# A change to a kernel

A Trainium2 kernel in raw Bass. Each change is traced through the code before it is run; then its result is given, and at the end why.

## The inputs

The reference program's inputs, by name, type and shape:

~~~text
L0_attn_hidden_states: float32 [8, 512, 128]
L0_attn_W_in: float32 [128, 256]
L0_attn_W_xproj: float32 [128, 40]
L0_attn_W_dt: float32 [8, 128]
L0_attn_b_dt: float32 [128]
L0_attn_A_log: float32 [128, 16]
L0_attn_D: float32 [128]
L0_attn_W_out: float32 [256, 128]
L0_attn_K_x: float32 [128, 1, 4]
L0_attn_b_x: float32 [128]
L0_attn_K_z: float32 [128, 1, 4]
L0_attn_b_z: float32 [128]
L0_ffn_router_w: float32 [16, 128]
L0_ffn_bias: float32 [16]
L0_ffn_gate_w: float32 [16, 128, 128]
L0_ffn_up_w: float32 [16, 128, 128]
L0_ffn_down_w: float32 [16, 128, 128]
L0_ffn_sh_gate_w: float32 [128, 256]
L0_ffn_sh_up_w: float32 [128, 256]
L0_ffn_sh_down_w: float32 [256, 128]
~~~

## The kernel

This version passes the check below. Parts that the changes do not touch are left out, as marked.

~~~python
import numpy as np
import concourse.bass as bass
from concourse import mybir
from collections import namedtuple
from contextlib import ExitStack
FP32 = mybir.dt.float32
F32R = mybir.dt.float32r
ALU = mybir.AluOpType
ACT = mybir.ActivationFunctionType
AX = mybir.AxisListType
P = 128
D = 128
BATCH, SEQ = 8, 512
TT = SEQ // P
E, NSH = 16, 2
NE = E + NSH
BLOCKS = BATCH * NE
GROUPS, TOP_EXPERTS, TOP_GROUPS = 4, 4, 2
EPG = E // GROUPS
ROUTE_SCALE = 2.5
NS, RANK, TAPS = 16, 8, 4
# ... lines 22 to 24 left out
C_SLOTS = 8
PARTS = 2
PAIRS = NS // 2
ALL_PAIRS = BATCH * PAIRS
RING = 4
# ... lines 30 to 33 left out
def need(eng, sem, n):
    if n > 0:
        eng.wait_ge(sem, n)
class Steps:
    def __init__(self, eng, sem, base):
        self.eng, self.sem, self.base, self.n = eng, sem, base, 0
    def do(self, ins):
        ins.then_inc(self.sem, 1)
        self.n += 1
    def settle(self):
        need(self.eng, self.sem, self.base + self.n)
def program(nc, x_in, w_in, w_xproj, w_dt, b_dt, a_log, d_skip, w_out, k_x, b_x, k_z, b_z,
            router_w, route_bias, gate_w, up_w, down_w, sh_gate_w, sh_up_w, sh_down_w, out):
    ctx = ExitStack()
    with ctx:
        def sb(name, shape, dt=FP32):
            return ctx.enter_context(nc.sbuf_tensor(name, shape, dt))
        x_sb = sb("x_sb", [P, BATCH, TT, D])
        ident = sb("ident", [P, P])
        w_hi = sb("w_hi", [P, NE, 3, P], F32R)
# ... lines 54 to 62 left out
        bank = [ctx.enter_context(nc.psum_tensor(f"bank{n}", [P, 2, SEQ], FP32)) for n in range(4)]
        router_sb = sb("router_sb", [P, E])
        bias_sb = sb("bias_sb", [P, E])
        sel_n_row = sb("sel_n_row", [P, NS])
# ... lines 67 to 78 stand in the diff
        act_lo = sb("act_lo", [P, LAG, SEQ], F32R)
        out_t = sb("out_t", [P, SEQ])
        c_rows = sb("c_rows", [4 * NS, 2, SEQ])
        c_ring = sb("c_ring", [P, C_SLOTS, SEQ])
        c_dram = nc.dram_tensor("c_dram", (2, BATCH, E, SEQ), FP32, kind="Internal").ap()
        c2_dram = nc.dram_tensor("c2_dram", (BATCH, NS, SEQ), FP32, kind="Internal").ap()
        th = sb("th", [P, 2 * TT, E])
        score = sb("score", [P, 2 * TT, E])
        biased = sb("biased", [P, 2 * TT, E])
        pair_sum = sb("pair_sum", [P, 2 * TT * GROUPS, 6])
        g_score = sb("g_score", [P, 2 * TT, GROUPS])
        g_ge = sb("g_ge", [P, 2 * TT, GROUPS, GROUPS])
# ... lines 91 to 93 left out
        masked = sb("masked", [P, 2 * TT, E])
        top8 = sb("top8", [P, 2 * TT, 8])
        above = sb("above", [P, 2 * TT, E])
        tied = sb("tied", [P, 2 * TT, E])
        n_above = sb("n_above", [P, 2 * TT])
        tie_at = sb("tie_at", [P, 2 * TT, E])
        picked = sb("picked", [P, 2 * TT, E])
        total = sb("total", [P, 2 * TT])
        comb = sb("comb", [P, 2 * TT, E])
# ... lines 103 to 128 left out
        setup = Setup(nc, ctx, shared)
        norm = Norm(nc, ctx, shared)
        f1 = Ffn(nc, ctx, shared, 0, setup, norm, c_dram[0], None)
        mamba = Mamba(nc, ctx, shared, setup, norm, c2_dram, f1)
        f2 = Ffn(nc, ctx, shared, 1, setup, norm, c_dram[1], out)
        f1.after, f2.mamba = mamba, mamba
        with nc.Block() as block:
# ... lines 136 to 142 left out
            def _(pool):
# ... lines 144 to 156 left out
                for g, _ in enumerate(f2.pool_blocks(pool)):
                    pass
            @block.scalar
            def _(ae):
# ... lines 161 to 168 stand in the diff
                        setup.act_delta_weight(ae, g - 33, f1.misc)
                    if g in HEAD_ACT:
                        next(head)
                front = f2.act_front_pieces(ae)
                for g, _ in enumerate(mamba.act_pairs(ae)):
                    if g in FRONT_ACT:
                        next(front)
                for _ in front:
                    pass
                tail = mamba.act_tail(ae)
# ... lines 179 to 181 left out
                f2.act_last(ae)
            @block.vector
            def _(dve):
                setup.dve_consts(dve)
# ... lines 186 to 193 stand in the diff
                for g, _ in enumerate(mamba.dve_pairs(dve)):
                    if g == 1:
                        f1.dve_last(dve, mamba.y_acc)
                    for _ in range(FRONT_DVE.get(g, 0)):
# ... lines 198 to 200 left out
                tail = mamba.dve_tail(dve)
                for g, _ in enumerate(f2.dve_blocks(dve)):
                    if g == 1:
                        next(tail)
                f2.dve_last(dve, f2.misc)
            @block.tensor
            def _(pe):
                f1.pe_front(pe)
                head = mamba.pe_head(pe)
                for g, _ in enumerate(f1.pe_blocks(pe)):
                    if g in (33, 34):
                        setup.pe_delta_weight(pe, g - 33, f1)
                    if g in HEAD_PE:
                        next(head)
                mamba.pe_between(pe)
                front = f2.pe_front_pieces(pe)
                for g, _ in enumerate(mamba.pe_pairs(pe)):
                    if g in FRONT_PE:
                        next(front)
# ... lines 220 to 239 stand in the diff
        def sem(name):
            return ctx.enter_context(nc.semaphore(name))
        self.x_loaded = [sem("x_first"), sem("x_second"), sem("x_rest")]
        self.router_loaded, self.bias_loaded, self.small_loaded = (
            sem("router_loaded"), sem("bias_loaded"), sem("small_loaded"))
        self.experts_loaded = [sem(f"experts_loaded{n}") for n in range(len(self.CHUNKS))]
# ... lines 246 to 252 stand in the diff
        m = self.m
        x_sb, stage, x_in = m["x_sb"], m["stage"], m["x_in"]
        def load_x(a, b, done):
            sp.dma_start(x_sb[:, a:b], x_in[a:b].rearrange("b (t p) d -> p b t d", p=P)).then_inc(done, 16)
        load_x(0, 1, self.x_loaded[0])
        sp.dma_start(m["router_sb"][:, :], m["router_w"]).then_inc(self.router_loaded, 16)
        for n, ((a, b), done) in enumerate(zip(self.CHUNKS, self.experts_loaded)):
# ... lines 260 to 265 left out
            for part, src in enumerate(srcs):
                sp.dma_start(stage[:, a:b, part, :], src).then_inc(done, 16)
# ... lines 268 to 280 left out
        for dst, src in small:
            sp.dma_start(dst, src).then_inc(self.small_loaded, 16)
# ... lines 283 to 287 left out
    def pool_first(self, pool):
        nc, m = self.nc, self.m
        nc.gpsimd.memset(m["ident"][:], 0.0).then_inc(self.idents, 1)
# ... lines 291 to 296 left out
        nc.gpsimd.affine_select(out=m["before"][:], in_=m["before"][:], compare_op=ALU.is_gt, fill=0.0, base=0,
                                pattern=[[1, GROUPS], [-1, GROUPS]], channel_multiplier=0).then_inc(self.idents, 1)
# ... lines 299 to 301 left out
        for part in range(PARTS):
            steps.settle()
            steps.do(nc.gpsimd.affine_select(out=row[:], in_=row[:], compare_op=ALU.not_equal, fill=1.0,
                                             base=-part * 2 * NS, pattern=[[-1, NS]], channel_multiplier=1))
# ... lines 306 to 328 stand in the diff
        self.nc.scalar.activation(self.m["w_hi"][:, a:b], self.m["stage"][:, a:b], ACT.Copy
                                  ).then_inc(self.hi_done, 1)
    def act_selector(self, ae):
        m = self.m
        ae.wait_ge(self.selects, self.SELECTS)
        self.nc.scalar.activation(m["sel_n"][:], m["sel_n_row"][:], ACT.Copy).then_inc(self.selector_done, 1)
    def pool_taps(self, pool, n):
# ... lines 336 to 338 left out
        self.nc.gpsimd.tensor_tensor(m["w_tap"][:, h, k, :], m["w_in_sb"][:, h, :], m["taps_row"][:, h, :, k],
                                     ALU.mult).then_inc(self.taps_done, 1)
# ... lines 341 to 352 left out
    def pe_delta_weight(self, pe, step, f1):
        nc, m = self.nc, self.m
        if step == 0:
            self.wait_small(pe)
            f1.onto_misc(pe, self.xp_act, 1)
            nc.tensor.transpose(f1.misc[0:RANK, 0:P], m["w_xp"][:, 0:RANK], m["ident"][:, :]).then_inc(self.xp_pe, 1)
        else:
            f1.onto_misc(pe, self.xp_act, 2)
            nc.tensor.matmul(f1.misc[:, 0:P], m["w_xp_t"][:, :], m["w_dt_sb"][:, :], start=True,
                             stop=True).then_inc(self.xp_pe, 1)
    def act_delta_weight(self, ae, step, misc):
        nc, m = self.nc, self.m
        ae.wait_ge(self.xp_pe, step + 1)
        dst, src = (m["w_xp_t"][:, :], misc[0:RANK, 0:P]) if step == 0 else (m["w_delta"][:, :], misc[:, 0:P])
        nc.scalar.activation(dst, src, ACT.Copy).then_inc(self.xp_act, 1)
# ... lines 368 to 375 left out
class Norm:
    ROW_STEPS = 2 * TT
    def __init__(self, nc, ctx, m):
        self.nc, self.m = nc, m
        def sem(name):
            return ctx.enter_context(nc.semaphore(f"norm_{name}"))
        self.step, self.mv_ready, self.var_ready, self.rstd_ready = (
            sem("step"), sem("mv_ready"), sem("var_ready"), sem("rstd_ready"))
        self.shift_ready, self.xn_ready, self.xt_ready = sem("shift_ready"), sem("xn_ready"), sem("xt_ready")
# ... lines 385 to 395 left out
    def pool_root(self, pool, r, rows):
        nc, m = self.nc, self.m
        q = slice(r % 2, r % 2 + rows)
        pool.wait_ge(self.mv_ready, r + rows)
        need(pool, self.xn_ready, r - 2 + rows)
        nc.gpsimd.tensor_scalar(m["var_eps"][:, q, :], m["mean_var"][:, q, :, 1], EPS, None, ALU.add
                                ).then_inc(self.var_ready, rows)
        pool.wait_ge(self.var_ready, r + rows)
        nc.gpsimd.tensor_tensor(m["rstd"][:, q, :], m["var_eps"][:, q, :], m["minus_half"][:, q, :], ALU.pow
                                ).then_inc(self.rstd_ready, rows)
    def dve_shift(self, dve, r, rows):
        nc, m = self.nc, self.m
        q = slice(r % 2, r % 2 + rows)
        dve.wait_ge(self.rstd_ready, r + rows)
        nc.vector.scalar_tensor_tensor(m["shift"][:, q, :], m["mean_var"][:, q, :, 0], -1.0, m["rstd"][:, q, :],
                                       ALU.mult, ALU.mult).then_inc(self.shift_ready, rows)
    def act_apply(self, ae, r):
# ... lines 413 to 416 left out
        for t in range(TT):
            last = nc.scalar.activation(m["xn"][:, q, t, :], m["x_sb"][:, r % BATCH, t, :], ACT.Identity,
                                        scale=m["rstd"][:, q, t:t + 1], bias=m["shift"][:, q, t:t + 1])
        last.then_inc(self.xn_ready, 1)
    def pe_transpose(self, pe, r, dst):
        nc, m = self.nc, self.m
        pe.wait_ge(self.xn_ready, r + 1)
        for t in range(TT):
            last = nc.tensor.transpose(dst[:, t * P:(t + 1) * P], m["xn"][:, r % 2, t, :], m["ident"][:, :])
        last.then_inc(self.xt_ready, 1)
Prep = namedtuple("Prep", "apply turn copy logits scores route comb_turn comb_copy")
# ... lines 428 to 435 stand in the diff
        bank = m["bank"]
        self.h_bank, self.u_bank, self.s_bank = bank[0], bank[1], bank[2]
        self.acc, self.misc = bank[3][:, 0, :], bank[3][:, 1, :]
        self.misc_reader = None
        self.mamba = self.after = None
        def sem(name):
            return ctx.enter_context(nc.semaphore(f"f{p + 1}_{name}"))
        self.h_ready, self.u_ready, self.sg_ready, self.w_done = (
            sem("h_ready"), sem("u_ready"), sem("sg_ready"), sem("w_done"))
        self.act_ready, self.hi_ready, self.lo_ready, self.down_done = (
            sem("act_ready"), sem("hi_ready"), sem("lo_ready"), sem("down_done"))
        self.acc_read, self.ot_ready, self.x_added = sem("acc_read"), sem("ot_ready"), sem("x_added")
        self.xt_copied, self.logits_ready, self.tanh_ready, self.score_ready = (
            sem("xt_copied"), sem("logits_ready"), sem("tanh_ready"), sem("score_ready"))
        self.x_hi_ready, self.x_lo_ready = sem("x_hi_ready"), sem("x_lo_ready")
        self.comb_ready, self.ct_ready, self.ct_copied, self.ct_stored = (
            sem("comb_ready"), sem("ct_ready"), sem("ct_copied"), sem("ct_stored"))
# ... lines 453 to 458 stand in the diff
                return r, g - at
        return None, None
    def steps_of(self, r):
        return QUICK if self.p == 0 and r == 2 else SLOW
# ... lines 463 to 466 left out
    def load_weights_of_rows(self, sp):
        m = self.m
        rows = None if self.out is None else self.out.rearrange("b (t p) d -> b p t d", p=P)
        def store_row(r):
            sp.wait_ge(self.ct_copied, r + 1)
            sp.dma_start(self.c_dram[r], m["c_rows"][0:E, r % 2, :]).then_inc(self.ct_stored, 16)
# ... lines 473 to 479 stand in the diff
                sp.dma_start(m["c_ring"][:, e % C_SLOTS, :], self.c_dram[r, e].partition_broadcast(P)
                             ).then_inc(self.c_loaded[e % C_SLOTS], 16)
                if e == 4 and r % 2 == 0 and r >= 2:
                    store_row(r + 1)
                if rows is not None and r and e == E - 4:
                    sp.wait_ge(self.x_added, r)
                    sp.dma_start(rows[r - 1], m["x_sb"][:, r - 1]).then_inc(self.stored, 16)
            if r == 0 or r % 2 and r + 1 < BATCH:
                store_row(r + 1)
        if rows is not None:
            sp.wait_ge(self.x_added, BATCH)
            sp.dma_start(rows[BATCH - 1], m["x_sb"][:, BATCH - 1]).then_inc(self.stored, 16)
            sp.wait_ge(self.stored, 16 * BATCH)
    def pool_low_x(self, pool, r):
        m, q = self.m, r % 2
        pool.wait_ge(self.x_hi_ready, r + 1)
        self.nc.gpsimd.tensor_tensor(m["x_lo"][:, q], m["xt"][:, q], m["x_hi"][:, q].bitcast(FP32),
                                     ALU.subtract).then_inc(self.x_lo_ready, 1)
# ... lines 498 to 506 left out
    def pool_blocks(self, pool):
        m = self.m
        for i in range(BATCH):
            for k in range(NE):
                g = i * NE + k
                if self.mamba and g == 0:
                    pool.wait_ge(self.mamba.out_ready, BATCH - 2)
                pool.wait_ge(self.hi_ready, g + 1)
                self.nc.gpsimd.tensor_tensor(m["act_lo"][:, g % LAG], m["act"][:, g % ACTS],
                                             m["act_hi"][:, g % LAG].bitcast(FP32),
                                             ALU.subtract).then_inc(self.lo_ready, 1)
# ... lines 518 to 523 left out
    def act_copy_xt(self, ae, r):
        nc, m = self.nc, self.m
        ae.wait_ge(self.norm.xt_ready, self.first + r + 1)
        need(ae, self.x_lo_ready, r - 1)
        nc.scalar.activation(m["xt"][:, r % 2], self.misc, ACT.Copy).then_inc(self.xt_copied, 1)
    def act_high_x(self, ae, r):
        nc, m = self.nc, self.m
        ae.wait_ge(self.xt_copied, r + 1)
        nc.scalar.activation(m["x_hi"][:, r % 2], m["xt"][:, r % 2], ACT.Copy).then_inc(self.x_hi_ready, 1)
    def act_scores(self, ae, r, rows):
        nc, m = self.nc, self.m
        b, tiles = self.rows_before(r), slice(TT * (r % 2), TT * (r % 2 + rows))
        flat = lambda v: v[:, tiles].rearrange("p t e -> p (t e)")
        ae.wait_ge(self.logits_ready, b + 1)
# ... lines 538 to 544 stand in the diff
        ae.wait_ge(self.ct_ready, r + 1)
        need(ae, self.ct_stored, 16 * (r - 1))
        nc.scalar.activation(m["c_rows"][0:E, r % 2], self.misc[0:E, :], ACT.Copy).then_inc(self.ct_copied, 1)
    def act_read_acc(self, ae, i):
        ae.wait_ge(self.down_done, (i + 1) * NE)
        need(ae, self.ot_ready, i)
        self.nc.scalar.activation(self.m["out_t"][:, :], self.acc, ACT.Copy, scale=0.5).then_inc(self.acc_read, 1)
    def act_front(self, ae):
        norm, setup = self.norm, self.setup
        self.nc.scalar.preload_act_table_set("silu_and_others")
        norm.act_apply(ae, self.first)
        self.act_copy_xt(ae, 0)
        self.act_high_x(ae, 0)
        setup.act_high_parts(ae, 0)
# ... lines 559 to 566 stand in the diff
        yield
        norm.act_apply(ae, self.first + 1)
        yield
        self.act_copy_xt(ae, 0)
        yield
        self.act_copy_xt(ae, 1)
# ... lines 573 to 584 stand in the diff
        if self.p:
            nc.scalar.preload_act_table_set("silu_and_others")
        for i in range(BATCH):
# ... lines 588 to 594 stand in the diff
                else:
                    if self.mamba and g == NSH:
                        ae.wait_ge(self.mamba.y_ready, BATCH)
# ... lines 598 to 615 stand in the diff
                if step in at.apply:
                    norm.act_apply(ae, self.first + r + at.apply.index(step))
                if step in at.copy:
                    self.act_copy_xt(ae, r + at.copy.index(step))
# ... lines 620 to 625 left out
                yield
    def act_last(self, ae):
        self.act_read_acc(ae, BATCH - 1)
    def dve_route(self, dve, r, rows):
# ... lines 630 to 658 stand in the diff
        s.settle()
        s.do(nc.vector.tensor_tensor(g_ge, g_ge, m["before"][:].unsqueeze(1).broadcast_to([P, nt, GROUPS, GROUPS]),
                                     ALU.mult))
        s.settle()
        s.do(nc.vector.tensor_tensor(g_ge, g_ge, g_gt, ALU.max))
        yield
        s.settle()
        s.do(nc.vector.tensor_reduce(g_rank, g_ge.rearrange("p t g h -> p (t g) h"), AX.X, ALU.add))
        s.settle()
        s.do(nc.vector.tensor_scalar(g_in, g_rank, float(TOP_GROUPS), None, ALU.is_lt))
# ... lines 669 to 675 stand in the diff
        s.settle()
        for t in range(nt):
            last = nc.vector.max(top8[:, t, :], masked[:, t, :])
            if t == TT - 1 and nt > TT:
# ... lines 680 to 688 left out
        s.do(nc.vector.tensor_reduce(n_above, above, AX.X, ALU.add))
        s.do(nc.vector.tensor_tensor_scan(flat(tie_at), flat(m["same_tile"][:, 0:nt]), flat(tied), 0.0,
                                          ALU.mult, ALU.add))
        yield
# ... lines 693 to 708 stand in the diff
        s.settle()
# ... lines 710 to 718 stand in the diff
        for r in range(2):
            setup.wait_row(dve, r)
# ... lines 721 to 726 stand in the diff
            pass
    def dve_front_pieces(self, dve):
        norm = self.norm
        for r in range(2):
# ... lines 731 to 736 left out
    def dve_add(self, dve, i, src):
        m = self.m
        dve.wait_ge(self.ot_ready, i + 1)
        self.nc.vector.tensor_tensor(m["x_sb"][:, i], m["x_sb"][:, i], src.rearrange("p (t d) -> p t d", t=TT),
                                     ALU.add).then_inc(self.x_added, 1)
    def dve_last(self, dve, src):
        self.dve_add(dve, BATCH - 1, src)
    def dve_blocks(self, dve):
        nc, m, norm = self.nc, self.m, self.norm
        routing = self.dve_route(dve, 1, 1) if self.p == 0 else None
        for i in range(BATCH):
            for k in range(NE):
                g, e = i * NE + k, k - NSH
# ... lines 750 to 758 stand in the diff
                    dve.wait_ge(self.w_done, w + 1)
                need(dve, self.lo_ready, g - ACTS + 1)
                nc.vector.tensor_tensor(m["act"][:, g % ACTS], m["sg"][:, g % 2], self.u_bank[:, g % 2],
                                        ALU.mult).then_inc(self.act_ready, 1)
# ... lines 763 to 771 stand in the diff
                if step in (1, 2):
                    norm.dve_aggregate(dve, self.first + r + step - 1)
                if step == 4:
                    norm.dve_shift(dve, self.first + r, 2)
                if step is not None:
                    route = self.steps_of(r).route
                    if step == min(route):
                        routing = self.dve_route(dve, r, 2)
# ... lines 780 to 782 left out
    def onto_misc(self, pe, sem, n):
        if self.misc_reader:
            pe.wait_ge(*self.misc_reader)
        self.misc_reader = sem, n
    def pe_transpose_xn(self, pe, r):
        self.onto_misc(pe, self.xt_copied, r + 1)
        self.norm.pe_transpose(pe, self.first + r, self.misc)
    def pe_logits(self, pe, r, rows):
        nc, m = self.nc, self.m
        self.onto_misc(pe, self.tanh_ready, self.rows_before(r) + 1)
        pe.wait_ge(self.xt_copied, r + rows)
        for n in range(rows * TT):
            q, t = (r + n // TT) % 2, n % TT
            last = nc.tensor.matmul(self.misc[:, n * E:(n + 1) * E], m["xt"][:, q, t * P:(t + 1) * P],
                                    m["router_sb"][:, :], start=True, stop=True)
        last.then_inc(self.logits_ready, 1)
    def pe_transpose_comb(self, pe, r):
        nc, m = self.nc, self.m
        self.onto_misc(pe, self.ct_copied, r + 1)
        pe.wait_ge(self.comb_ready, self.rows_before(r) + 1)
        for t in range(TT):
# ... lines 804 to 815 stand in the diff
        first, last = k == 0, k == NE - 1
        nc.tensor.matmul(self.acc, hi, m["act_hi"][:, j % LAG], start=first, stop=False, skip_group_check=True)
        nc.tensor.matmul(self.acc, lo, m["act_hi"][:, j % LAG], start=False, stop=False, skip_group_check=True)
        nc.tensor.matmul(self.acc, hi, m["act_lo"][:, j % LAG], start=False, stop=last,
                         skip_group_check=True).then_inc(self.down_done, 1)
# ... lines 821 to 826 left out
    def pe_product(self, pe, dst, n, g):
# ... lines 828 to 832 left out
        nc.tensor.matmul(dst, m["w_hi"][:, k, n, :], x_hi, start=True, stop=False)
        nc.tensor.matmul(dst, m["w_lo"][:, k, n, :], x_hi, start=False, stop=False)
        if k == 0:
            pe.wait_ge(self.x_lo_ready, i + 1)
        return nc.tensor.matmul(dst, m["w_hi"][:, k, n, :], x_lo, start=False, stop=True)
    def pe_front(self, pe):
        pe.wait_ge(self.setup.idents, 4)
# ... lines 840 to 847 stand in the diff
        self.pe_transpose_xn(pe, 0)
        yield
        self.pe_transpose_xn(pe, 1)
# ... lines 851 to 855 left out
    def pe_blocks(self, pe):
        for i in range(BATCH):
            for k in range(NE):
                g = i * NE + k
                if self.p == 0 and i == 0:
                    self.setup.pe_wait_parts(pe, k)
                if self.mamba and g == 0:
                    pe.wait_ge(self.mamba.scan_done, ALL_PAIRS - 1)
# ... lines 864 to 867 left out
                if self.mamba and g == 0:
                    pe.wait_ge(self.mamba.scan_done, ALL_PAIRS)
                need(pe, self.act_ready, g - 1)
# ... lines 871 to 879 stand in the diff
                    self.pe_transpose_out(pe, i - 1, self.misc)
                r, step = self.step_of(g)
                at = self.steps_of(r)
# ... lines 883 to 894 left out
class Mamba:
# ... lines 896 to 898 left out
    def __init__(self, nc, ctx, m, setup, norm, c_dram, f1):
        self.nc, self.m, self.setup, self.norm, self.c_dram, self.f1 = nc, m, setup, norm, c_dram, f1
        bank = m["bank"]
        self.b_bank = bank[0], bank[1]
        self.y_acc, self.misc = bank[2][:, 0, :], bank[2][:, 1, :]
# ... lines 904 to 909 left out
        sg, act = m["sg"], m["act"]
# ... lines 911 to 916 left out
        def sem(name):
            return ctx.enter_context(nc.semaphore(f"mb_{name}"))
        self.xt_copied, self.conv_x, self.conv_z = sem("xt_copied"), sem("conv_x"), sem("conv_z")
        self.u_gated, self.z_gated, self.raw_copied = sem("u_gated"), sem("z_gated"), sem("raw_copied")
        self.bc_ready, self.dt_ready = sem("bc_ready"), sem("dt_ready")
        self.rows_copied, self.parts_ready, self.c_stored = sem("rows_copied"), sem("parts_ready"), sem("c_stored")
        self.c_loaded = [sem(f"c_loaded{n}") for n in range(RING)]
        self.soft_act, self.soft_mul, self.du_ready = sem("soft_act"), sem("soft_mul"), sem("du_ready")
        self.b_ready, self.decay_ready, self.zeroed = sem("b_ready"), sem("decay_ready"), sem("zeroed")
        self.in_done, self.scan_done, self.mul_done, self.sum_done = (
            sem("in_done"), sem("scan_done"), sem("mul_done"), sem("sum_done"))
# ... lines 928 to 991 left out
                nc.gpsimd.tensor_tensor(self.state(g), self.state(g), m["c_ring"][:, 2 * (n % RING):2 * (n % RING) + 2],
                                        ALU.mult).then_inc(self.mul_done, 1)
                yield
    def act_copy_xt(self, ae, r, src):
        ae.wait_ge(self.norm.xt_ready, BATCH + r + 1)
        need(ae, self.conv_z, r)
        self.nc.scalar.activation(self.m["x_pad"][:, 1:SEQ + 1], src, ACT.Copy).then_inc(self.xt_copied, 1)
    def act_raw(self, ae, r, h, src):
        ae.wait_ge(self.conv_z if h else self.conv_x, r + 1)
        dst = self.z_rows[r] if h else self.m["u"][:, r]
# ... lines 1002 to 1030 left out
    def act_soft(self, ae, r, src, then=None):
# ... lines 1032 to 1036 left out
        s.do(nc.scalar.activation(absolute, src, ACT.Abs, bias=m["b_dt_sb"][:, 0:1]))
        s.do(nc.scalar.activation(relu, src, ACT.Relu, bias=m["b_dt_sb"][:, 0:1]))
# ... lines 1039 to 1041 left out
        s.do(nc.scalar.activation(e, absolute, ACT.Exp, scale=-1.0))
# ... lines 1043 to 1053 left out
        for n, factor in enumerate(factors):
            scale = LOG1P_SCALE if n == len(factors) - 1 else 1.0
            s.do(nc.scalar.activation(factor, factor, ACT.Identity, scale=scale,
                                      bias=m["log_consts"][:, 2 * n + 1:2 * n + 2]))
        assert s.n == self.ACT_SOFT
        yield
    def act_decays(self, ae, g):
# ... lines 1061 to 1067 left out
        for s in range(2):
            nc.scalar.activation(self.decay[:, g % RING, s, 1:SEQ], m["delta"][:, i % 2, 1:SEQ], ACT.Exp,
                                 scale=m["a_neg"][:, 2 * n + s:2 * n + s + 1]).then_inc(self.decay_ready, 1)
    def act_copy_y(self, ae, i):
        ae.wait_ge(self.sum_done, (i + 1) * PAIRS)
        need(ae, self.out_ready, i)
        self.nc.scalar.activation(self.m["y_sb"][:, :], self.y_acc, ACT.Copy).then_inc(self.y_ready, 1)
    def act_head(self, ae):
        misc = self.f1.misc
# ... lines 1077 to 1105 left out
    def act_pairs(self, ae):
        self.setup.nc.scalar.preload_act_table_set("exp_and_others")
        ae.wait_ge(self.setup.a_step, 3)
# ... lines 1109 to 1112 left out
        for i in range(BATCH):
            softening = self.act_soft(ae, i + 1, self.front[:, 1, :])
            for n in range(PAIRS):
                g = i * PAIRS + n
                if g + 2 < ALL_PAIRS:
                    self.act_decays(ae, g + 2)
# ... lines 1119 to 1128 stand in the diff
                    self.act_copy_xt(ae, i + 3, self.misc)
                if n == 7 and i + 2 < BATCH:
                    self.act_gelus(ae, i + 2)
                yield
# ... lines 1133 to 1135 left out
    def dve_head(self, dve):
# ... lines 1137 to 1139 left out
        nc.vector.memset(self.decay[:, 0:RING - 1, :, 0:1], 0.0).then_inc(self.zeroed, 1)
# ... lines 1141 to 1167 left out
        nc.vector.tensor_tensor(m["du"][:, 0], m["delta"][:, 0], m["u"][:, 0], ALU.mult).then_inc(self.du_ready, 1)
        nc.vector.memset(self.decay[:, RING - 1, :, 0:1], 0.0).then_inc(self.zeroed, 1)
        yield
    def dve_input(self, dve, g):
# ... lines 1172 to 1177 left out
        nc.vector.tensor_tensor(b, m["du"][:, i % 2].unsqueeze(1).broadcast_to([P, 2, SEQ]), b,
                                ALU.mult).then_inc(self.in_done, 1)
    def dve_add(self, dve, i):
        m = self.m
        dve.wait_ge(self.out_ready, i + 1)
        self.nc.vector.tensor_tensor(m["x_sb"][:, i], m["x_sb"][:, i], self.misc.rearrange("p (t d) -> p t d", t=TT),
                                     ALU.add).then_inc(self.x_added, 1)
    def dve_pairs(self, dve):
        nc, norm = self.nc, self.norm
        flat = lambda v: v.rearrange("p s l -> p (s l)")
        self.dve_input(dve, 0)
        for i in range(BATCH):
            for n in range(PAIRS):
                g = i * PAIRS + n
# ... lines 1192 to 1197 stand in the diff
                if g + 1 < ALL_PAIRS:
                    self.dve_input(dve, g + 1)
                if i % 2 and i + 3 < BATCH:
                    if n in (0, 1):
# ... lines 1202 to 1249 left out
            last = self.nc.tensor.matmul(self.y_acc, self.m["ident"][:, :], self.state(g).rearrange(
                "p s l -> p s l")[:, s, :], start=False, stop=(n == PAIRS - 1 and s == 1), skip_group_check=True)
# ... lines 1252 to 1269 left out
    def pe_head(self, pe):
        f1, misc = self.f1, self.f1.misc
# ... lines 1272 to 1290 left out
        f1 = self.f1
# ... lines 1292 to 1361 left out
        elif name in ("L0_attn_K_x", "L0_attn_K_z"):
# ... lines 1363 to 1372 left out
~~~

## The check

Each version is built for the chip and then run in the instruction-level simulator with its race detector on. The run must end, and the outputs must be finite and agree with the reference within bounds. A version can fail by a data race, a semaphore race, a deadlock, NaN or inf, wrong values, a read of memory that it has not written, or a refusal by the build. The simulator fills memory that was never written with NaN and refuses most reads of bytes that still belong to an earlier tile.

## Change 1, to the kernel above

~~~diff
--- before.py
+++ after.py
@@ -67,12 +67,12 @@
         before = sb("before", [P, GROUPS, GROUPS])
         same_tile = sb("same_tile", [P, 2 * TT, E])
         xt = sb("xt", [P, 2, SEQ])
-        with nc.sbuf_tensor("states", [P, 2, 2, SEQ], FP32) as states:
-            pass
         x_parts = sb("x_parts", [P, 2, 2, SEQ], F32R)
         x_hi, x_lo = x_parts[:, :, 0], x_parts[:, :, 1]
         sg = sb("sg", [P, 2, SEQ])
         act = sb("act", [P, ACTS, SEQ])
+        with nc.sbuf_tensor("states", [P, 2, 2, SEQ], FP32) as states:
+            pass
         act_hi = sb("act_hi", [P, LAG, SEQ], F32R)
         with nc.sbuf_tensor("z_third", [P, SEQ], FP32) as z_third:
             pass
@@ -161,8 +161,8 @@
                 f1.act_front(ae)
                 head = mamba.act_head(ae)
                 for g, _ in enumerate(f1.act_blocks(ae)):
-                    if g < 3:
-                        setup.act_high_parts(ae, g + 2)
+                    if g in (0, 3, 6):
+                        setup.act_high_parts(ae, 2 + g // 3)
                     if g == 22:
                         setup.act_selector(ae)
                     if g in (33, 34):
@@ -186,8 +186,8 @@
                 f1.dve_front(dve)
                 head = mamba.dve_head(dve)
                 for g, _ in enumerate(f1.dve_blocks(dve)):
-                    if g in (3, 5):
-                        setup.dve_low_part(dve, 3 if g == 3 else 4)
+                    if g in (4, 8):
+                        setup.dve_low_part(dve, 2 + g // 4)
                     if g in HEAD_DVE:
                         next(head)
                 front = f2.dve_front_pieces(dve)
@@ -220,20 +220,22 @@
                 tail = mamba.pe_tail(pe)
                 next(tail)
                 for g, _ in enumerate(f2.pe_blocks(pe)):
-                    if g < 3:
+                    if g == 0:
+                        next(tail)
+                        next(tail)
+                    if g == 1:
                         next(tail)
                 f2.pe_last(pe)
 HEAD_DVE = (101, 102, 104, 126, 127, 129, 134, 135, 136, 137)
 HEAD_POOL = (102, 127, 129)
 HEAD_ACT = (105, 106, 109, 113, 117, 120, 124, 125, 128, 131, 132, 133, 135, 137)
 HEAD_PE = (108, 111, 112, 115, 116, 119, 122, 123, 127, 130, 133, 134)
-FRONT_DVE = {41: 1, 43: 1, 45: 1, 55: 2, 56: 2, 57: 2, 58: 2, 59: 2, 60: 2, 61: 1}
-FRONT_POOL = (44, 63)
-FRONT_ACT = (46, 49, 50, 52, 54, 62, 63)
-FRONT_PE = (49, 51, 53, 62)
+FRONT_DVE = {41: 1, 43: 1, 45: 1, 54: 2, 55: 2, 56: 2, 57: 2, 58: 2, 59: 1, 60: 1, 61: 1}
+FRONT_POOL = (44, 58)
+FRONT_ACT = (46, 48, 50, 52, 54, 56, 62)
+FRONT_PE = (49, 51, 52, 61)
 class Setup:
     CHUNKS = [(0, NSH), (NSH, 6), (6, 10), (10, 14), (14, NE)]
-    POOL_CHUNKS = 3
     SELECTS = 1 + PARTS
     def __init__(self, nc, ctx, m):
         self.nc, self.m = nc, m
@@ -246,7 +248,7 @@
         self.idents, self.selects, self.consts, self.halves = (
             sem("idents"), sem("selects"), sem("consts"), sem("halves"))
         self.selector_done, self.edges = sem("selector_done"), sem("edges")
-        self.hi_done, self.lo_pool, self.lo_dve = sem("hi_done"), sem("lo_pool"), sem("lo_dve")
+        self.hi_done, self.lo_done = sem("hi_done"), [sem(f"lo_done{n}") for n in range(len(self.CHUNKS))]
         self.taps_done, self.xp_pe, self.xp_act = sem("taps_done"), sem("xp_pe"), sem("xp_act")
         self.a_step = sem("a_step")
     def load(self, sp):
@@ -306,23 +308,21 @@
         assert steps.n == self.SELECTS
         for v in (m["x_pad"][:, 0:1], m["x_pad"][:, SEQ + 1:SEQ + TAPS - 1], m["bc_parts"][:].bitcast(FP32)):
             nc.gpsimd.memset(v, 0.0).then_inc(self.edges, 1)
-    def low_part(self, engine, queue, n, done):
+    def low_part(self, engine, queue, n):
         a, b = self.CHUNKS[n]
         flat = lambda v: v[:, a:b].rearrange("p e n c -> p (e n c)")
         queue.wait_ge(self.hi_done, n + 1)
         engine.tensor_tensor(flat(self.m["w_lo"]), flat(self.m["stage"]),
-                             flat(self.m["w_hi"]).bitcast(FP32), ALU.subtract).then_inc(done, 1)
+                             flat(self.m["w_hi"]).bitcast(FP32), ALU.subtract).then_inc(self.lo_done[n], 1)
     def pool_low_parts(self, pool):
-        for n in range(self.POOL_CHUNKS):
-            self.low_part(self.nc.gpsimd, pool, n, self.lo_pool)
+        for n in (1, 2):
+            self.low_part(self.nc.gpsimd, pool, n)
     def dve_low_part(self, dve, n):
-        self.low_part(self.nc.vector, dve, n, self.lo_dve)
+        self.low_part(self.nc.vector, dve, n)
     def pe_wait_parts(self, pe, k):
         for n, (a, _) in enumerate(self.CHUNKS):
-            if k == a and n < self.POOL_CHUNKS:
-                pe.wait_ge(self.lo_pool, n + 1)
-            elif k == a:
-                pe.wait_ge(self.lo_dve, n + 1 - self.POOL_CHUNKS)
+            if k == a:
+                pe.wait_ge(self.lo_done[n], 1)
     def act_high_parts(self, ae, n):
         a, b = self.CHUNKS[n]
         ae.wait_ge(self.experts_loaded[n], 48)
@@ -428,8 +428,8 @@
 SLOW = Prep((6, 7), (8, 10), (9, 11), 13, 14, {15 + n: 1 for n in range(13)}, (30, 32), (31, 33))
 QUICK = Prep((5, 6), (7, 9), (8, 10), 12, 13, {14 + n: 2 for n in range(7)}, (23, 25), (24, 26))
 class Ffn:
-    ROUTE_STEPS = 30
-    PAIRED = {2: 6, 4: 37, 6: 73}, {2: 1, 4: 37, 6: 73}
+    FIRST_STEPS, ROUTE_STEPS = 27, 25
+    PAIRED = {2: 9, 4: 37, 6: 73}, {2: 1, 4: 37, 6: 73}
     def __init__(self, nc, ctx, m, p, setup, norm, c_dram, out):
         self.nc, self.m, self.p, self.setup, self.norm = nc, m, p, setup, norm
         self.c_dram, self.out, self.first = c_dram, out, p * 2 * BATCH
@@ -453,6 +453,13 @@
         self.c_loaded = [sem(f"c_loaded{n}") for n in range(C_SLOTS)]
         self.route_step = sem("route_step")
         self.stored = sem("stored") if out is not None else None
+        self.spread_ready = sem("spread_ready") if out is None else None
+        self.scratch = self.s_bank[:, 1, :] if out is None else self.acc
+    def route_score(self, r, rows):
+        nt = rows * TT
+        if r == 0:
+            return self.scratch[:, 0:nt * E].rearrange("p (t e) -> p t e", t=nt)
+        return self.m["score"][:, TT * (r % 2):TT * (r % 2) + nt]
     def step_of(self, g):
         for r, at in reversed(self.PAIRED[self.p].items()):
             if at <= g < at + 2 * NE:
@@ -473,7 +480,7 @@
         store_row(0)
         for r in range(BATCH):
             sp.wait_ge(self.ct_stored, 16 * (r + 1))
-            for e in range(E):
+            for e in range(2 if self.p == 0 and r == 0 else 0, E):
                 if self.mamba and r == 0 and e < C_SLOTS:
                     sp.wait_ge(self.mamba.mul_done, ALL_PAIRS - RING + e // 2 + 1)
                 need(sp, self.w_done, r * E + e - C_SLOTS + 1)
@@ -538,7 +545,7 @@
         nc.scalar.activation(flat(m["th"]), self.misc[:, 0:rows * TT * E], ACT.Tanh, scale=0.5
                              ).then_inc(self.tanh_ready, 1)
         ae.wait_ge(self.tanh_ready, b + 1)
-        nc.scalar.activation(flat(m["score"]), flat(m["th"]), ACT.Copy, scale=0.5, bias=0.5
+        nc.scalar.activation(self.route_score(r, rows).rearrange("p t e -> p (t e)"), flat(m["th"]), ACT.Copy, scale=0.5, bias=0.5
                              ).then_inc(self.score_ready, 1)
     def act_copy_ct(self, ae, r):
         nc, m = self.nc, self.m
@@ -559,8 +566,6 @@
         self.act_scores(ae, 0, 1)
         norm.act_apply(ae, self.first + 1)
         setup.act_high_parts(ae, 1)
-        self.act_copy_xt(ae, 1)
-        self.act_scores(ae, 1, 1)
     def act_front_pieces(self, ae):
         norm = self.norm
         norm.act_apply(ae, self.first)
@@ -573,12 +578,11 @@
         yield
         self.act_scores(ae, 0, 2)
         yield
+        self.act_high_x(ae, 0)
+        yield
         ae.wait_ge(self.mamba.c_stored, 16 * BATCH)
         ae.wait_ge(self.mamba.parts_ready, BATCH)
         self.act_copy_ct(ae, 0)
-        yield
-        ae.wait_ge(self.mamba.sum_done, ALL_PAIRS - RING + 1)
-        self.act_high_x(ae, 0)
         yield
     def act_blocks(self, ae):
         nc, m, norm = self.nc, self.m, self.norm
@@ -588,7 +592,7 @@
             for k in range(NE):
                 g = i * NE + k
                 ae.wait_ge(self.h_ready, g + 1)
-                if k < NSH:
+                if k < NSH or self.p == 0 and g < NSH + 2:
                     need(ae, self.act_ready, g - 1)
                     nc.scalar.activation(m["sg"][:, g % 2], self.h_bank[:, g % 2], ACT.Silu
                                          ).then_inc(self.sg_ready, 1)
@@ -598,18 +602,26 @@
                     if self.mamba and g == NSH + 1:
                         ae.wait_ge(self.mamba.x_added, BATCH)
                     need(ae, self.w_done, i * E + k - NSH - 1)
+                    if self.p == 0 and g == 5:
+                        ae.wait_ge(self.comb_ready, 1)
                     nc.scalar.activation(self.s_bank[:, g % 2], self.h_bank[:, g % 2], ACT.Silu
                                          ).then_inc(self.sg_ready, 1)
+                if self.p == 0 and g == 2:
+                    self.act_copy_ct(ae, 0)
                 for j in ([g - 2] if g > 1 else []) + ([g - 1, g] if g == BLOCKS - 1 else []):
                     ae.wait_ge(self.act_ready, j + 1)
                     need(ae, self.down_done, j - LAG + 1)
+                    if self.mamba and j in (0, 2):
+                        ae.wait_ge(self.mamba.sum_done, ALL_PAIRS - RING + 1 + j // 2)
                     nc.scalar.activation(m["act_hi"][:, j % LAG], m["act"][:, j % ACTS], ACT.Copy
                                          ).then_inc(self.hi_ready, 1)
                 if i and k == LAG - 1:
                     self.act_read_acc(ae, i - 1)
-                if self.p == 0 and g == 2:
-                    self.act_copy_ct(ae, 0)
-                if g == (1 if self.p else 13):
+                if self.p == 0 and g == 1:
+                    self.act_copy_xt(ae, 1)
+                if self.p == 0 and g == 5:
+                    self.act_scores(ae, 1, 1)
+                if g == (1 if self.p else 15):
                     self.act_copy_ct(ae, 1)
                 r, step = self.step_of(g)
                 at = self.steps_of(r)
@@ -630,29 +642,44 @@
         nc, m = self.nc, self.m
         b, nt = self.rows_before(r), rows * TT
         tiles = slice(TT * (r % 2), TT * (r % 2) + nt)
-        s = Steps(dve, self.route_step, b * self.ROUTE_STEPS)
+        s = Steps(dve, self.route_step, self.FIRST_STEPS + (b - 1) * self.ROUTE_STEPS if b else 0)
         (biased, pair_sum, g_score, g_ge, g_gt, masked, top8, above, tied, n_above, tie_at, picked, total) = (
             m[n][:, 0:nt * m[n].shape[1] // (2 * TT)] for n in (
                 "biased pair_sum g_score g_ge g_gt masked top8 above tied n_above tie_at picked total").split())
         g_rank, g_in = m["g_rank"][:, 0:nt * GROUPS], m["g_in"][:, 0:nt * GROUPS]
-        score, comb = m["score"][:, tiles], m["comb"][:, tiles]
+        score, comb = self.route_score(r, rows), m["comb"][:, tiles]
+        if r == 0:
+            part = lambda n: self.scratch[:, n * nt * E:(n + 1) * nt * E].rearrange("p (t e) -> p t e", t=nt)
+            rest = lambda n: self.scratch[:, 3 * nt * E:3 * nt * E + nt * n]
+            biased_too = masked = part(1)
+            g_ge = part(2).rearrange("p t (g h) -> p t g h", g=GROUPS)
+            tied = part(2)
+            g_score_too, n_above, weighted = rest(GROUPS).rearrange("p (t g) -> p t g", t=nt), rest(1), part(3)
+        else:
+            biased_too, g_score_too, weighted = biased, g_score, picked
         flat = lambda a: a.rearrange("p t e -> p (t e)")
         grouped = lambda a: a.rearrange("p t (g e) -> p (t g) e", g=GROUPS)
         gs = g_score.rearrange("p t g -> p (t g)")
         dve.wait_ge(self.score_ready, b + 1)
         s.do(nc.vector.tensor_tensor(biased, score, m["bias_sb"][:].unsqueeze(1).broadcast_to([P, nt, E]), ALU.add))
         s.settle()
-        b4, at = grouped(biased), 0
+        if r == 0:
+            s.do(nc.vector.tensor_tensor(biased_too, score, m["bias_sb"][:].unsqueeze(1).broadcast_to([P, nt, E]),
+                                         ALU.add))
+            s.settle()
+        b4, b4_too, at = grouped(biased), grouped(biased_too), 0
         for gap in range(1, EPG):
             n = EPG - gap
-            s.do(nc.vector.tensor_tensor(pair_sum[:, :, at:at + n], b4[:, :, 0:n], b4[:, :, gap:EPG], ALU.add))
+            s.do(nc.vector.tensor_tensor(pair_sum[:, :, at:at + n], b4[:, :, 0:n], b4_too[:, :, gap:EPG], ALU.add))
             at += n
         yield
         s.settle()
         s.do(nc.vector.tensor_reduce(gs, pair_sum, AX.X, ALU.max))
+        if r == 0:
+            s.do(nc.vector.tensor_reduce(g_score_too.rearrange("p t g -> p (t g)"), pair_sum, AX.X, ALU.max))
         s.settle()
         other = g_score.unsqueeze(2).broadcast_to([P, nt, GROUPS, GROUPS])
-        own = g_score.unsqueeze(3).broadcast_to([P, nt, GROUPS, GROUPS])
+        own = g_score_too.unsqueeze(3).broadcast_to([P, nt, GROUPS, GROUPS])
         s.do(nc.vector.tensor_tensor(g_ge, other, own, ALU.is_ge))
         s.do(nc.vector.tensor_tensor(g_gt, other, own, ALU.is_gt))
         yield
@@ -669,7 +696,7 @@
         yield
         s.settle()
         g_in_e = g_in.unsqueeze(2).broadcast_to([P, nt * GROUPS, EPG])
-        s.do(nc.vector.tensor_tensor(grouped(masked), grouped(biased), g_in_e, ALU.mult))
+        s.do(nc.vector.tensor_tensor(grouped(masked), b4_too, g_in_e, ALU.mult))
         s.settle()
         s.do(nc.vector.scalar_tensor_tensor(grouped(masked), g_in_e, -1.0, grouped(masked), ALU.add, ALU.add))
         yield
@@ -693,16 +720,16 @@
         s.settle()
         s.do(nc.vector.tensor_tensor(tie_at, tie_at, n_above.unsqueeze(2).broadcast_to([P, nt, E]), ALU.add))
         s.settle()
-        s.do(nc.vector.scalar_tensor_tensor(flat(picked), flat(tie_at), float(TOP_EXPERTS), flat(tied),
+        s.do(nc.vector.scalar_tensor_tensor(flat(weighted), flat(tie_at), float(TOP_EXPERTS), flat(tied),
                                             ALU.is_le, ALU.mult))
         yield
         s.settle()
-        s.do(nc.vector.tensor_tensor(picked, picked, above, ALU.add))
-        s.settle()
-        s.do(nc.vector.tensor_tensor(picked, picked, score, ALU.mult))
-        yield
-        s.settle()
-        s.do(nc.vector.tensor_reduce(total, picked, AX.X, ALU.add))
+        s.do(nc.vector.tensor_tensor(picked, weighted, above, ALU.add))
+        s.settle()
+        s.do(nc.vector.tensor_tensor(weighted, picked, score, ALU.mult))
+        yield
+        s.settle()
+        s.do(nc.vector.tensor_reduce(total, weighted, AX.X, ALU.add))
         s.settle()
         s.do(nc.vector.tensor_scalar(total, total, 1e-20, None, ALU.add))
         yield
@@ -710,9 +737,9 @@
         s.do(nc.vector.reciprocal(total, total))
         s.settle()
         need(dve, self.ct_ready, r + rows - 2)
-        nc.vector.scalar_tensor_tensor(comb, picked, ROUTE_SCALE, total.unsqueeze(2).broadcast_to([P, nt, E]),
+        nc.vector.scalar_tensor_tensor(comb, weighted, ROUTE_SCALE, total.unsqueeze(2).broadcast_to([P, nt, E]),
                                        ALU.mult, ALU.mult).then_inc(self.comb_ready, 1)
-        self.ROUTE_STEPS = s.n
+        assert s.n == (self.ROUTE_STEPS if r else self.FIRST_STEPS), s.n
         yield
     def dve_front(self, dve):
         norm, setup = self.norm, self.setup
@@ -721,6 +748,7 @@
             norm.dve_stats(dve, r)
             norm.dve_aggregate(dve, r)
             norm.dve_shift(dve, r, 1)
+        setup.dve_low_part(dve, 0)
         dve.wait_ge(setup.bias_loaded, 16)
         dve.wait_ge(setup.idents, 4)
         for _ in self.dve_route(dve, 0, 1):
@@ -750,9 +778,15 @@
                 dve.wait_ge(self.sg_ready, g + 1)
                 if k >= NSH:
                     w = i * E + e
-                    dve.wait_ge(self.c_loaded[e % C_SLOTS], 16 * (w // C_SLOTS + 1))
+                    silu, weight = self.s_bank[:, g % 2], m["c_ring"][:, e % C_SLOTS, :]
+                    if self.p == 0 and w < 2:
+                        silu, weight = m["sg"][:, g % 2], (self.misc, self.acc)[w]
+                        dve.wait_ge(self.spread_ready, w + 1)
+                    else:
+                        skipped = 1 if self.p == 0 and e % C_SLOTS < 2 else 0
+                        dve.wait_ge(self.c_loaded[e % C_SLOTS], 16 * (w // C_SLOTS + 1 - skipped))
                     need(dve, self.act_ready, g - 1)
-                    nc.vector.tensor_tensor(m["sg"][:, g % 2], self.s_bank[:, g % 2], m["c_ring"][:, e % C_SLOTS, :],
+                    nc.vector.tensor_tensor(m["sg"][:, g % 2], silu, weight,
                                             ALU.mult).then_inc(self.w_done, 1)
                 dve.wait_ge(self.u_ready, g + 1)
                 if k >= NSH:
@@ -763,9 +797,11 @@
                 r, step = self.step_of(g)
                 if i and k == 6:
                     self.dve_add(dve, i - 1, self.misc)
-                if self.p == 0 and g < 13:
+                if self.p == 0 and 6 <= g < 14:
                     next(routing, None)
-                if g == 6 and self.p == 0:
+                    if g < 10:
+                        next(routing, None)
+                if g == 9 and self.p == 0:
                     self.setup.wait_row(dve, 2)
                 if step in (0, 1):
                     norm.dve_stats(dve, self.first + r + step)
@@ -804,12 +840,20 @@
             last = nc.tensor.transpose(self.misc[0:E, t * P:(t + 1) * P], m["comb"][:, TT * (r % 2) + t, :],
                                        m["ident"][:, :])
         last.then_inc(self.ct_ready, 1)
+    def pe_spread_first(self, pe):
+        self.onto_misc(pe, self.w_done, 1)
+        pe.wait_ge(self.ct_copied, 1)
+        for e, dst in enumerate((self.misc, self.acc)):
+            self.nc.tensor.matmul(dst, self.m["ident"][0:E, e:e + 1].broadcast_to([E, P]),
+                                  self.m["c_rows"][0:E, 0, :], start=True, stop=True).then_inc(self.spread_ready, 1)
     def pe_down(self, pe, j):
         nc, m = self.nc, self.m
         i, k = divmod(j, NE)
         pe.wait_ge(self.lo_ready, j + 1)
         if k == 0:
             need(pe, self.acc_read, i)
+            if self.p == 0 and i == 0:
+                pe.wait_ge(self.w_done, 2)
             if self.mamba and i == 0:
                 pe.wait_ge(self.mamba.rows_copied, 2 * BATCH)
         hi, lo = m["w_hi"][:, k, 2, :], m["w_lo"][:, k, 2, :]
@@ -840,8 +884,6 @@
         self.pe_transpose_xn(pe, 0)
         pe.wait_ge(self.setup.router_loaded, 16)
         self.pe_logits(pe, 0, 1)
-        self.pe_transpose_xn(pe, 1)
-        self.pe_logits(pe, 1, 1)
     def pe_front_pieces(self, pe):
         mamba = self.mamba
         pe.wait_ge(mamba.soft_act, mamba.SQUARES + (BATCH - 2) * mamba.ACT_SOFT + 2)
@@ -871,9 +913,15 @@
                 self.pe_product(pe, self.u_bank[:, g % 2], 1, g).then_inc(self.u_ready, 1)
                 if k >= LAG:
                     self.pe_down(pe, g - LAG)
+                if self.p == 0 and g == 1:
+                    self.pe_transpose_xn(pe, 1)
                 if self.p == 0 and g == 2:
                     self.pe_transpose_comb(pe, 0)
-                if g == (1 if self.p else 12):
+                if self.p == 0 and g == 3:
+                    self.pe_spread_first(pe)
+                if self.p == 0 and g == 4:
+                    self.pe_logits(pe, 1, 1)
+                if g == (1 if self.p else 14):
                     self.pe_transpose_comb(pe, 1)
                 if i and k == 5:
                     self.onto_misc(pe, self.x_added, i)
@@ -1119,10 +1167,10 @@
                 if n == 0 and i + 1 < BATCH:
                     self.act_parts(ae, i + 1, self.front[:, 0, :])
                     next(softening)
+                if n == 2 and i:
+                    self.act_copy_y(ae, i - 1)
                 if n in (1, 2) and i + 1 < BATCH:
                     next(softening)
-                if n == 3 and i:
-                    self.act_copy_y(ae, i - 1)
                 if n == 4 and i + 3 < BATCH:
                     self.norm.act_apply(ae, BATCH + i + 3)
                 if n == 7 and i + 3 < BATCH:
@@ -1192,6 +1240,8 @@
                 dve.wait_ge(self.decay_ready, 2 * g + 2)
                 dve.wait_ge(self.in_done, g + 1)
                 need(dve, self.sum_done, g - RING + 1)
+                if g < 2:
+                    dve.wait_ge(self.f1.down_done, BLOCKS - 2 + 2 * g)
                 nc.vector.tensor_tensor_scan(flat(self.state(g)), flat(self.decay[:, g % RING]),
                                              flat(self.b_bank[g % 2][:]), 0.0, ALU.mult, ALU.add
                                              ).then_inc(self.scan_done, 1)
~~~

### Trace

Step 1. The diff, in order.
- `states` now frees just before `act_hi`, so it overlays `act_hi` instead of `x_parts`.
- `act_high_parts` 2, 3, 4 run at ACT g=0, 3, 6. DVE low parts 3, 4 run at g=4, 8, and part 0 runs in `dve_front`.
- `pe_tail` takes two pieces after g=0 and one after g=1. The FRONT tables shift.
- `lo_done[n]` replaces `lo_pool`/`lo_dve`.
- Row 2 preparation starts at g=9.
- `scratch` in PSUM (f1: `s_bank[:,1]`, f2: `acc`) serves the route of r=0.
- Row 0 of f1 skips DMA for e=0,1. `pe_spread_first` writes those weights into `misc` and `acc`.
- f1 row 1 turn, copy, logits and scores move into the blocks; its route, already there, shifts to g=6..13.
- `act_high_x(0)` of f2 loses its wait, and `act_hi` j=0,2 gain waits. `act_copy_y` moves to n=2. Scans 0,1 wait on `f1.down_done`.

Step 2. Does the `states` overlay protect both directions? `states` is 2*2*512*4 = 8192 bytes, four `act_hi` slots. LAG is left out. The waits `BLOCKS - 2 + 2 * g` give 142 and 144. With LAG=4, slots 0,1 are last used by j=140,141 and slots 2,3 by 142,143, an exact fit. Going into f2, j=0 waits for `sum_done` 61 (pair 60, ring slot 0) and j=2 waits for 62 (pair 61, slot 1). j=1 follows j=0 on ACT. Both directions are ordered if `state` puts ring slots 0,1 there, a mapping that is left out. `x_parts` no longer holds states, so dropping the wait before `act_high_x(0)` is consistent.

Step 3. Parts. PE k=0 waits `lo_done[0]`, from DVE after `hi_done` 1, which ACT gives in its front. Pool does chunks 1,2, and `hi_done` 3 comes after ACT block 0. PE needs chunk 2 only at k=6. Chunk 3: ACT after g=3, DVE after g=4, PE k=10. Chunk 4: ACT 6, DVE 8, PE 14. No circular wait appears. Each chunk has its own semaphore with one increment.

Step 4. Is any DVE instruction of the r=0 route given two PSUM tensors, where the PSUM page says the second reads as zeros?
- `biased_too`: score PSUM, bias SBUF.
- `pair_sum`: `b4` SBUF, `b4_too` PSUM.
- `g_ge`, `g_gt`: `other` from SBUF `g_score`, `own` PSUM.
- `g_ge` times `before`, then max with SBUF `g_gt`: one PSUM each.
- `masked` from `b4_too` and SBUF `g_in_e`: one.
- `tie_at` (SBUF) plus PSUM `n_above`: one. `weighted` from `tie_at` and PSUM `tied`: one.
- `picked` (SBUF) from `weighted` and SBUF `above`. Then `weighted` from SBUF `picked` and PSUM score. `comb` takes `weighted` and SBUF `total`.
Every printed line has at most one. The lines making `above` and `tied` are left out.

Step 5. Do scratch parts collide? f1: nt*E=64, four parts, 256 columns. f2: 128 each, exactly 512, one bank. `masked` overwrites `biased_too` in place; its last other reader was `pair_sum`. `tied` replaces the dead `g_ge`. `n_above` replaces `g_score_too`. `weighted` overwrites `n_above` only after the `tie_at` add and `s.settle()`. Each dependent pair has a settle between.

Step 6. Count of steps for r≠0: 1+3+1+2+1+1+2+2, one for the max group, `above`, `tied`, `n_above`, scan, `tie_at`, then weighted, picked, weighted, total, add, reciprocal: 25. r=0 adds two: 27. The base `FIRST_STEPS + (b - 1) * ROUTE_STEPS if b else 0` gives 0, 27, 52.

Step 7. Who else uses the scratch banks? f1: `s_bank[:,1]` is next written by ACT at g=5, after `comb_ready` 1, since g=3 goes to `sg`. f2: `acc` is bank 3, first half. Mamba's `front` definition is left out; its `front[:,0]` is read by `act_parts` for row 7 at pair 48. `act_scores` follows on ACT at 54. The first `pe_down` of f2 follows PE's own wait on `comb_ready`, so DVE is finished. No collision shows.

Step 8. f1 first blocks on `misc`. PE g=1 waits tanh 1 and turns row 1; ACT g=1 copies it. PE g=2 waits `xt_copied` 2 and turns comb 0; ACT g=2 copies after its silu. PE g=3 waits `ct_copied` 1 and spreads into `misc` and `acc`. DVE g=2 waits `spread_ready` 1, and PE g=3 itself needs only `act_ready` 2, from block 1. PE g=4 needs `act_ready` 3, from DVE g=2, now free. `pe_down(0)` waits `w_done` 2 before starting `acc`; DVE g=3 can give it without PE g=4. Logits 1 wait `w_done` 1 and `xt_copied` 2; ACT g=5 scores. The chain closes.

Step 9. Spread value: lhsT is `ident[0:16, e]` repeated over 128 columns, K=16, N=512, so each partition receives c_rows[e]. Both operands are FP32 and each output is one bank. DVE multiplies SBUF `sg` with one PSUM weight. Both operands are legal as far as the rules state.

Step 10. `c_loaded`: slot 0 is first loaded by e=8, and w=8 waits 16*(1+1-1)=16. w=16 waits 32 after the second load; w=2 waits 16 on slot 2. SP's load of e=8 waits `w_done` 1. Counts match. f2 skips nothing.

Step 11. Route of row 1: DVE g=6..9 takes two pieces, 10..13 one, 12 in all. f2's table gives 16, being 3 norm pieces and 13 for two rows, whose extra yield belongs to `nt > TT`; one row then has 12. Comb 1 is ready after g=13, PE turns it at 14, ACT copies at 15. Row 2 turns at 9+7=16 and waits for that copy. `wait_row(2)` at g=9 precedes the stats of step 0. QUICK's route starts at g=23, with `routing` free.

Step 12. Front schedule of f2. ACT has seven pieces for seven entries; DVE still 16. PE turns at 49 and 51, logits at 52 after ACT's copy at 52; scores at 54, DVE from 54 to 61. PE's comb piece at 61 waits on DVE's pair 61, which includes `dve_input(62)`. If PE made b(62) only in its step 62, this would hang. The deciding PE lines are left out; `dve_input(0)` before the loop suggests PE runs one ahead, but that is not shown.

Step 13. Tail: `y_ready` 8 must precede ACT g=2. Last PE piece follows g=1, so `h_ready` 2 exists and ACT can reach its copy. DVE's add after g=1 waits for it, while PE g=2 needs only `act_ready` 1. `act_copy_y` at n=2 waits for `sum_done` 8i; decays through g+2 are already issued, so the scans can proceed. PE's sum position is unseen.

Step 14. No printed line yields a failure. The riskiest new access is `pe_spread_first` writing `acc`, closed by `pe.wait_ge(self.w_done, 2)` before the first down product; next are the PSUM operands of the route, closed in step 4. The leftover doubt is a hang at pair 61 or n=2, through unseen PE order. The forecast is a pass.

Verdict before the run: it passes the check (chance of passing: 80 in 100).

### Result

The version deadlocked.

~~~text
DeadlockException: Deadlock detected!
simulate(): machine quiescent with 34 timeline(s) still parked — deadlock:
  core 0 I-159: parked on SemWait { wait: SyncWait { sync_type: semaphore, id: 153, ant_name: Some("f1_ct_copied"), wait_mode: sem_ge_imm, wait_value: Some(4), wait_reg: None }, receive_overhead_ns: 0 }
  core 0 I-2115: parked on SemWait { wait: SyncWait { sync_type: semaphore, id: 124, ant_name: Some("xp_pe"), wait_mode: sem_ge_imm, wait_value: Some(2), wait_reg: None }, receive_overhead_ns: 8 }
  core 0 I-4874: parked on SemWait { wait: SyncWait { sync_type: semaphore, id: 136, ant_name: Some("f1_sg_ready"), wait_mode: sem_ge_imm, wait_value: Some(36), wait_reg: None }, receive_overhead_ns: 11 }
  core 0 I-8265: parked on SemWait { wait: SyncWait { sync_type: semaphore, id: 153, ant_name: Some("f1_ct_copied"), wait_mode: sem_ge_imm, wait_value: Some(4), wait_reg: None }, receive_overhead_ns: 29 }
[cut]
~~~

## Trying a fix

One `f1_ct_copied` wait for 4 fits SP's `store_row(3)`, the other PE's `onto_misc`; `xp_pe` 2 is ACT in `act_delta_weight` step 1; `f1_sg_ready` 36 is DVE at g=35. Moving row 2 from 6 to 9 in `PAIRED` puts `QUICK.comb_turn` (23, 25) at g=32, 34 and `comb_copy` (24, 26) at 33, 35. PE turns comb 3 at g=34, then `pe_delta_weight` step 1 waits for its copy. ACT copies it at g=35, but after g=34 first waits for `xp_pe` 2: a cycle. A repair must put both delta steps after that copy, on both engines. After g=35 and 36 does so; the next printed user of `misc` is `pe_transpose_out` at g=41. Moving row 2 back would undo the change. Later pairs keep their starts.

~~~diff
--- before.py
+++ after.py
@@ -166,6 +166,6 @@
                     if g == 22:
                         setup.act_selector(ae)
-                    if g in (33, 34):
-                        setup.act_delta_weight(ae, g - 33, f1.misc)
+                    if g in (35, 36):
+                        setup.act_delta_weight(ae, g - 35, f1.misc)
                     if g in HEAD_ACT:
                         next(head)
@@ -209,6 +209,6 @@
                 head = mamba.pe_head(pe)
                 for g, _ in enumerate(f1.pe_blocks(pe)):
-                    if g in (33, 34):
-                        setup.pe_delta_weight(pe, g - 33, f1)
+                    if g in (35, 36):
+                        setup.pe_delta_weight(pe, g - 35, f1)
                     if g in HEAD_PE:
                         next(head)
~~~

ACT copies comb 3 inside block 35, before its first delta wait, so PE's wait for `ct_copied` 4 closes. The second delta step follows directly and waits for `xp_act` 1, which also covers `w_xp_t`. No count changes, and `misc` is free until g=41. The remaining risk is a later fault that this one hid, chiefly in the front schedule of f2 around pair 61 or in the `states` overlay; the printed lines make a pass the likelier outcome. Chance of passing: 77 in 100.

The patched version passed the check.

The run confirms the cycle and its cure at g=35 and 36; a chip was not tried. The lines of `pe_blocks` and `act_blocks` that act on `comb_turn` and `comb_copy` are left out; their place in the blocks is inferred from the table, and the waits in the message and the passing patch fit it. Nothing of change 1 is given up. The cause's "must put both delta steps after that copy" is too strong: step 0 at 33 is not in the cycle, and on the printed lines both steps could also stand before the turn at g=32, for instance at 30 and 31, which no run tested.

## Why change 1 failed

The deciding rule comes from the code: each engine's queue issues in order, so a wait cannot pass when its increment stands behind a wait for something that the waiter gives only after its own wait. In f1's blocks `onto_misc` makes every new writer of `misc` wait for the last reader, whichever engine that is.

Before the change the turns fell at g=29, 31 and the copies at 30, 32, all before the delta steps at 33, 34. A chip would hang too (not run).

The trace in hindsight. Step 11 recomputed only the early part of the shifted schedule: "Row 2 turns at 9+7=16". It stopped before `comb_turn` and `comb_copy`, and no step visited `pe_delta_weight` or `act_delta_weight`, which use the same `misc`. It was assumed that the later users of `misc` kept their order against them.

Adding 9 to the last two fields of `QUICK` and setting the results beside the fixed 33, 34 would have shown the crossing.

Step 14's "No printed line yields a failure" is therefore false. The hangs that it did fear, at pair 61 and at n=2 of the pairs, did not occur in the patched version, which keeps those lines. The counts of 27 and 25 steps in step 6 agree with the code's own assert, which the run passed, and the waits 142 and 144 in step 2 hold on a recount.

To carry over. When the start of a scheduled sequence moves, add the new start to every field of its table, the last included, and interleave the results with each fixed-index user of the same scratch bank. Ahead of its read of the bank, an engine must not wait for anything that another engine gives only after waiting for that read, directly or through a third engine.
